# A change to a kernel

A Trainium2 kernel in Tile for eight cores. Each change is traced through the code before it is run; then its result is given, and at the end why.

## The inputs

From the reference program:

~~~python
kernel_name = 'mk_adaln_d1_jaxref_r8_d33931'
~~~

The reference program's inputs, by name, type and shape, before any split over the cores:

~~~text
L0_attn_x: bfloat16 [2, 1024, 256]
L0_attn_weight_qkv: bfloat16 [3072, 256]
L0_attn_weight_proj: bfloat16 [256, 2048]
L0_ffn_SU_ug: bfloat16 [256]
L0_ffn_SU_dp: bfloat16 [1024]
L0_ffn_Wscale_ug: bfloat16 [2048]
L0_ffn_Wscale_dp: bfloat16 [256]
L0_ffn_W_up: bfloat16 [1024, 256]
L0_ffn_W_gate: bfloat16 [1024, 256]
L0_ffn_W_down: bfloat16 [256, 1024]
L0_c: bfloat16 [2, 256]
L0_wmod: bfloat16 [256, 1536]
~~~

## The kernel

This version passes the check below.

~~~python
import contextlib
import numpy as np
import ml_dtypes
import concourse.bass as bass
from concourse import mybir
BF = mybir.dt.bfloat16
F32 = mybir.dt.float32
ALU = mybir.AluOpType
ACTF = mybir.ActivationFunctionType
G8 = [list(range(8))]
SCALE = 1.0 / float(np.sqrt(128.0))
def input_shard_spec():
    all8 = ("core_a", "core_b", "hbm")
    grp = ("core_b", "hbm")
    return {
        "L0_attn_x": ("core_a", None, None),
        "L0_c": ("core_a", None),
        "L0_attn_weight_qkv": (grp, None),
        "L0_attn_weight_proj": (None, grp),
        "L0_ffn_W_up": (all8, None),
        "L0_ffn_W_gate": (all8, None),
        "L0_ffn_W_down": (all8, None),
    }
def _hadamard(n):
    h = np.ones((1, 1), np.float32)
    while h.shape[0] < n:
        h = np.block([[h, h], [h, -h]])
    return h
def _consts():
    had = _hadamard(128)
    k = np.arange(128)
    mask = np.where(k[None, :] >= k[:, None], 3.0e38, 0.0).astype(np.float32)
    sel = np.zeros((128, 4, 128), np.float32)
    for r in range(8):
        for p in range(16):
            for blk in range(4):
                sel[r * 16 + p, blk, (r // 4) * 64 + blk * 16 + p] = 1.0
    return np.concatenate([mask, had, -had, sel.reshape(128, 512)], axis=1).astype(ml_dtypes.bfloat16)
def kernel(tc, ins, outs):
    nc = tc.nc
    out = outs[0]
    iddram = nc.inline_tensor(np.eye(128, dtype=np.float32).astype(ml_dtypes.bfloat16), name="kident")
    cdram = nc.inline_tensor(_consts(), name="kconsts")
    with contextlib.ExitStack() as es:
        cp = es.enter_context(tc.tile_pool(name="const", bufs=1))
        wk = es.enter_context(tc.tile_pool(name="work", bufs=2))
        wo = es.enter_context(tc.tile_pool(name="wo", bufs=3))
        ep = es.enter_context(tc.tile_pool(name="ep", bufs=1))
        pp = es.enter_context(tc.tile_pool(name="pp", bufs=6))
        psS = es.enter_context(tc.psum_pool(name="psS", bufs=2))
        psO = es.enter_context(tc.psum_pool(name="psO", bufs=4))
        psM = es.enter_context(tc.psum_pool(name="psM", bufs=2))
        ms = contextlib.ExitStack()
        ms.enter_context(tc.manual_schedule())
        def mps(name="m", dt=F32, w=512):
            return psM.tile([128, w], dt, name=name, tag="m")
        def sps(name="s", dt=F32, w=512):
            return psS.tile([128, w], dt, name=name, tag="s")
        def ops(name="o", dt=F32, w=258):
            return psO.tile([128, w], dt, name=name, tag="o")
        xt = cp.tile([128, 8, 256], BF, name="xt")
        xr = ins["L0_attn_x"][0].rearrange("(t p) f -> p t f", p=128)
        cc2 = cp.tile([128, 2], BF, name="cc2")
        ident = cp.tile([128, 128], BF, name="ident")
        wm = cp.tile([128, 2, 1536], BF, name="wm")
        wmr = ins["L0_wmod"].rearrange("(t p) f -> p t f", p=128)
        wq = cp.tile([128, 6, 256], BF, name="wq")
        kc = cp.tile([128, 896], BF, name="kc")
        mask = kc[:, 0:128]
        had = kc[:, 128:256]
        nhad = kc[:, 256:384]
        sel = kc[:, 384:896].rearrange("p (b t) -> p b t", b=4)
        rows = cp.tile([14, 128], BF, name="rows")
        wug = cp.tile([128, 2, 256], BF, name="wug")
        wdn = cp.tile([32, 1024], BF, name="wdn")
        wp = cp.tile([128, 2, 512], BF, name="wp")
        nc.sync.dma_start(out=xt[:, 0:2, :], in_=xr[:, 0:2, :])
        nc.sync.dma_start(out=cc2[:], in_=ins["L0_c"][0].rearrange("(t p) -> p t", p=128))
        nc.sync.dma_start(out=xt[:, 2:4, :], in_=xr[:, 2:4, :])
        nc.sync.dma_start(out=ident[:], in_=iddram[:, :])
        nc.sync.dma_start(out=wq[:], in_=ins["L0_attn_weight_qkv"].rearrange("(t p) f -> p t f", p=128))
        nc.sync.dma_start(out=wm[:, :, 0:512], in_=wmr[:, :, 0:512])
        nc.sync.dma_start(out=xt[:, 4:8, :], in_=xr[:, 4:8, :])
        nc.sync.dma_start(out=kc[:], in_=cdram[:, :])
        nc.sync.dma_start(out=wm[:, :, 512:1536], in_=wmr[:, :, 512:1536])
        nc.sync.dma_start(out=rows[0:8, :], in_=ins["L0_ffn_SU_dp"].rearrange("(t f) -> t f", f=128))
        nc.sync.dma_start(out=rows[8:10, :], in_=ins["L0_ffn_SU_ug"].rearrange("(t f) -> t f", f=128))
        nc.sync.dma_start(out=rows[10:12, :], in_=ins["L0_ffn_Wscale_dp"].rearrange("(t f) -> t f", f=128))
        pid = nc.sync.partition_id()
        ws = ins["L0_ffn_Wscale_ug"].rearrange("(u t f) -> u t f", u=2, f=128)
        nc.sync.dma_start(out=rows[12:14, :], in_=ws[:, bass.ds(pid, 1), :].rearrange("u t f -> (u t) f"))
        nc.sync.dma_start(out=wp[:], in_=ins["L0_attn_weight_proj"].rearrange("(t p) f -> p t f", p=128))
        nc.sync.dma_start(out=wug[:, 0, :], in_=ins["L0_ffn_W_up"][:, :])
        nc.sync.dma_start(out=wug[:, 1, :], in_=ins["L0_ffn_W_gate"][:, :])
        nc.sync.dma_start(out=wdn[:], in_=ins["L0_ffn_W_down"][:, :])
        wrm = cp.tile([128, 512], BF, name="wrm")
        nc.vector.memset(wrm[:], 0.0)
        tl = cp.tile([128, 1], F32, name="tl")
        nc.scalar.activation(tl[:], wrm[:, 0:1], ACTF.Tanh)
        vS = cp.tile([128, 8, 130], BF, name="vS")
        nc.vector.memset(vS[:, :, 128:130], 1.0)
        wps = mps("warm")
        def warm(n, w=512):
            for _ in range(n):
                nc.tensor.matmul(wps[:, 0:w], lhsT=wrm[:, 0:128], rhs=wrm[:, 0:w], start=True, stop=True)
        warm(9)
        stats = cp.tile([128, 8, 6], F32, name="stats")
        mv = cp.tile([128, 8, 2], F32, name="mv")
        rstd = cp.tile([128, 8], F32, name="rstd")
        ve = cp.tile([128, 8], F32, name="ve")
        nhalf = cp.tile([128, 8], F32, name="nhalf")
        nc.gpsimd.memset(nhalf[:], -0.5)
        nmr = cp.tile([128, 8], F32, name="nmr")
        xn = cp.tile([128, 8, 256], BF, name="xn")
        hT = cp.tile([128, 2, 1024], BF, name="hT")
        qT = cp.tile([128, 8, 4, 128], BF, name="qT")
        kT = cp.tile([128, 1024], BF, name="kT")
        wqT = cp.tile([128, 2, 768], BF, name="wqT")
        modT = cp.tile([128, 12], F32, name="modT")
        g1a = cp.tile([128, 2], F32, name="g1a")
        def ln_stats(j, n=2):
            for t in range(2 * j, 2 * j + n):
                nc.vector.bn_stats(stats[:, t, :], xt[:, t, :])
            for t in range(2 * j, 2 * j + n):
                nc.vector.bn_aggr(mv[:, t, :], stats[:, t, :])
            s = slice(2 * j, 2 * j + n)
            nc.vector.tensor_scalar(ve[:, s], mv[:, s, 1], 1e-5, None, ALU.add)
            nc.gpsimd.tensor_tensor(rstd[:, s], ve[:, s], nhalf[:, s], ALU.pow)
        def norm_dve(t):
            nc.vector.tensor_scalar(xn[:, t, :], xt[:, t, :], mv[:, t, 0:1], rstd[:, t:t + 1], ALU.subtract, ALU.mult)
        def norm_act(t):
            nc.vector.scalar_tensor_tensor(nmr[:, t:t + 1], mv[:, t, 0:1], -1.0, rstd[:, t:t + 1], ALU.mult, ALU.mult)
            nc.scalar.activation(xn[:, t, :], xt[:, t, :], ACTF.Identity, scale=rstd[:, t:t + 1], bias=nmr[:, t:t + 1])
        def ln_transpose(j):
            p0 = ops("xT", BF, 256)
            p1 = ops("xT", BF, 256)
            for u in range(2):
                for f, ps in ((0, p0), (1, p1)):
                    nc.tensor.transpose(ps[:, u * 128:u * 128 + 128], xn[:, 2 * j + u, f * 128:f * 128 + 128], ident[:])
            nc.scalar.activation(hT[:, 0, j * 256:j * 256 + 256], p0[:], ACTF.Identity, scale=g1a[:, 0:1], bias=modT[:, 0:1])
            nc.vector.tensor_scalar(hT[:, 1, j * 256:j * 256 + 256], p1[:], g1a[:, 1:2], modT[:, 1:2], ALU.mult, ALU.add)
        def k_half(hf):
            tok = slice(hf * 512, hf * 512 + 512)
            ps = ops("k", F32, 512)
            for t in range(2):
                nc.tensor.matmul(ps[:], lhsT=wqT[:, t, 512:640], rhs=hT[:, t, tok], start=(t == 0), stop=(t == 1))
            nc.scalar.copy(kT[:, tok], ps[:])
        def q_half(hf, h):
            tok = slice(hf * 512, hf * 512 + 512)
            ps = ops("q", F32, 512)
            for t in range(2):
                nc.tensor.matmul(ps[:], lhsT=wqT[:, t, h * 128:h * 128 + 128], rhs=hT[:, t, tok], start=(t == 0), stop=(t == 1))
            dst = qT[:, 4 * hf:4 * hf + 4, h, :]
            src = ps[:].rearrange("p (b q) -> p b q", b=4)
            if hf == 0 or h != 3:
                nc.scalar.copy(dst, src)
            else:
                nc.vector.tensor_copy(dst, src)
        def v_half(hf):
            ps = ops("v", F32, 512)
            for m in range(4):
                for t in range(2):
                    nc.tensor.matmul(ps[:, m * 128:m * 128 + 128], lhsT=hT[:, t, hf * 512 + m * 128:hf * 512 + m * 128 + 128], rhs=wqT[:, t, 640:768], start=(t == 0), stop=(t == 1))
            nc.vector.tensor_copy(vS[:, 4 * hf:4 * hf + 4, 0:128], ps[:].rearrange("p (m d) -> p m d", m=4))
        ln_stats(0)
        ch = cp.tile([128, 2], F32, name="ch")
        nc.vector.tensor_scalar(ch[:], cc2[:], 0.5, None, ALU.mult)
        th = cp.tile([128, 2], F32, name="th")
        nc.scalar.activation(th[:], cc2[:], ACTF.Tanh, scale=0.5)
        scT = cp.tile([128, 2], BF, name="scT")
        nc.vector.scalar_tensor_tensor(scT[:], th[:], 1.0, ch[:], ALU.add, ALU.mult)
        ps = mps("mod1")
        ln_stats(1)
        pws = []
        for t in range(2):
            pw = sps("wt", BF, 768)
            for m in range(6):
                nc.tensor.transpose(pw[:, m * 128:m * 128 + 128], wq[:, m, t * 128:t * 128 + 128], ident[:])
            pws.append(pw)
        norm_act(1)
        norm_dve(0)
        nc.scalar.copy(wqT[:, 0, :], pws[0][:])
        for o in range(4):
            for t in range(2):
                nc.tensor.matmul(ps[:, o:o + 1], lhsT=wm[:, t, o * 128:o * 128 + 128], rhs=scT[:, t:t + 1], start=(t == 0), stop=(t == 1))
        norm_dve(2)
        norm_dve(3)
        nc.vector.tensor_scalar(g1a[:], ps[:, 2:4], 1.0, None, ALU.add)
        nc.vector.tensor_copy(modT[:, 0:4], ps[:, 0:4])
        nc.vector.tensor_copy(wqT[:, 1, :], pws[1][:])
        ln_transpose(0)
        warm(1)
        ln_transpose(1)
        warm(1)
        ln_stats(2)
        ln_stats(3)
        for t in range(4, 8):
            norm_dve(t)
        k_half(0)
        q_half(0, 0)
        q_half(0, 1)
        q_half(0, 2)
        q_half(0, 3)
        v_half(0)
        ln_transpose(2)
        ln_transpose(3)
        vec = cp.tile([128, 14], F32, name="vec")
        def t_vec():
            ps = mps("vt", BF, 16)
            nc.tensor.transpose(ps[:, 0:14], rows[:], ident[0:14, 0:14])
            nc.vector.tensor_copy(vec[:], ps[:, 0:14])
        def clamp_gate(dst, src, tmp):
            nc.gpsimd.tensor_scalar(tmp, src, 0.0, 2.0, ALU.is_ge, ALU.mult)
            nc.gpsimd.tensor_scalar(tmp, tmp, -1.0, None, ALU.add)
            nc.gpsimd.tensor_tensor(dst, src, tmp, ALU.mult)
            nc.gpsimd.tensor_scalar(dst, dst, 0.25, None, ALU.max)
            nc.gpsimd.tensor_tensor(dst, dst, tmp, ALU.mult)
        def diag(dst, col):
            nc.gpsimd.tensor_tensor(dst, ident[:], col.broadcast_to([128, 128]), ALU.mult)
        gate = cp.tile([128, 12], F32, name="gate")
        gtmp = cp.tile([128, 12], F32, name="gtmp")
        dga = cp.tile([128, 2, 128], BF, name="dga")
        pay = cp.tile([128, 784], BF, name="pay")
        nc.vector.memset(pay[:, 780:784], 0.0)
        def t_mod():
            ps = mps("mod2")
            for o in range(4, 12):
                for t in range(2):
                    nc.tensor.matmul(ps[:, o:o + 1], lhsT=wm[:, t, o * 128:o * 128 + 128], rhs=scT[:, t:t + 1], start=(t == 0), stop=(t == 1))
            nc.vector.tensor_copy(modT[:, 4:12], ps[:, 4:12])
            clamp_gate(gate[:, 4:12], modT[:, 4:12], gtmp[:, 4:12])
            for t in range(2):
                diag(dga[:, t, :], gate[:, 4 + t:5 + t])
        def t_payx():
            gw = wk.tile([128, 6], F32, name="gw")
            nc.gpsimd.tensor_scalar(gw[:, 0:2], modT[:, 8:10], 1.0, None, ALU.add)
            nc.gpsimd.tensor_copy(gw[:, 2:4], modT[:, 6:8])
            nc.gpsimd.tensor_tensor(gw[:, 4:6], gate[:, 10:12], vec[:, 10:12], ALU.mult)
            nc.gpsimd.tensor_copy(pay[:, 768:774], gw[:])
            nc.gpsimd.tensor_tensor(pay[:, 774:780], gw[:], pay[:, 768:774], ALU.subtract)
        wpT = cp.tile([128, 4, 256], BF, name="wpT")
        def t_wp(pr):
            ps = mps("wpt")
            for h in range(2):
                for t in range(2):
                    nc.tensor.matmul(ps[:, h * 256 + t * 128:h * 256 + t * 128 + 128], lhsT=wp[:, t, (2 * pr + h) * 128:(2 * pr + h) * 128 + 128], rhs=dga[:, t, :], start=True, stop=True)
            nc.scalar.copy(wpT[:, 2 * pr:2 * pr + 2, :], ps[:].rearrange("p (h f) -> p h f", h=2))
        dg = cp.tile([128, 2, 128], BF, name="dg")
        wt1 = cp.tile([128, 2, 256], BF, name="wt1")
        wd1 = cp.tile([128, 256], BF, name="wd1")
        bt = [cp.tile([128, 8, 32], F32, name="bt%d" % s) for s in range(4)]
        wall = cp.tile([128, 8, 784], BF, name="wall")
        def t_dg():
            for u in range(2):
                diag(dg[:, u, :], vec[:, 12 + u:13 + u])
        def t_wt1():
            ps = mps("wt1p")
            for t in range(2):
                for u in range(2):
                    nc.tensor.matmul(ps[:, t * 256 + u * 128:t * 256 + u * 128 + 128], lhsT=wug[:, u, t * 128:t * 128 + 128], rhs=dg[:, u, :], start=True, stop=True)
            nc.scalar.copy(wt1[:], ps[:].rearrange("p (t f) -> p t f", t=2))
        def t_wdt():
            ps = mps("wdt", BF, 256)
            for b in range(8):
                nc.tensor.transpose(ps[:, b * 32:b * 32 + 32], wdn[:, b * 128:b * 128 + 128], ident[0:32, 0:32])
            nc.vector.tensor_copy(wd1[:], ps[:])
        def t_wh():
            ps = mps("wh")
            for a in range(2):
                for t in range(2):
                    nc.tensor.matmul(ps[:, a * 256:a * 256 + 256], lhsT=(nhad if a == 1 and t == 1 else had), rhs=wt1[:, t, :], start=(t == 0), stop=(t == 1))
            for a in range(2):
                nc.vector.tensor_scalar(pay[:, a * 256:a * 256 + 256], ps[:, a * 256:a * 256 + 256], vec[:, 8 + a:9 + a], 1.0 / 16.0, ALU.mult, ALU.mult)
        def t_wdh():
            ps = mps("wdh", F32, 256)
            nc.tensor.matmul(ps[:], lhsT=had, rhs=wd1[:], start=True, stop=True)
            nc.vector.tensor_scalar(bt[0][:].rearrange("p b o -> p (b o)"), ps[:], 1.0 / 32.0, None, ALU.mult)
            for s in range(3):
                src = bt[s][:].rearrange("p (a c d) o -> p c a (d o)", c=2, d=1 << s)
                dst = bt[s + 1][:].rearrange("p (a c d) o -> p c a (d o)", c=2, d=1 << s)
                nc.gpsimd.tensor_tensor(dst[:, 0], src[:, 0], src[:, 1], ALU.add)
                nc.gpsimd.tensor_tensor(dst[:, 1], src[:, 0], src[:, 1], ALU.subtract)
            nc.gpsimd.tensor_tensor(pay[:, 512:768].rearrange("p (b o) -> p b o", b=8), bt[3][:], vec[:, 0:8].unsqueeze(2).broadcast_to([128, 8, 32]), ALU.mult)
        def exch(dst, src, **pat):
            with tc.collective(replica_groups=G8, shared_outs=[dst], sems=1) as cc:
                (recv,) = cc.sems
                inc = cc.remote_dma_broadcast_einops(dst, src, remote_sem=recv, **pat)
                cc.wait_inc(recv, inc, acquire=[dst])
        def t_wgather():
            exch(wall[:], pay[:], repeat="R p f -> S p R f")
        GB = cp.tile([128, 256], F32, name="GB")
        gcol = cp.tile([128, 2, 4, 64], BF, name="gcol")
        mx = cp.tile([128, 2, 4], F32, name="mx")
        def t_gcol():
            nc.vector.tensor_tensor(mx[:], wall[:, 0:8:4, 768:772], wall[:, 0:8:4, 774:778], ALU.add)
            for b in range(2):
                for hl in range(2):
                    nc.gpsimd.tensor_copy(gcol[:, b, 2 * hl:2 * hl + 2], wall[:, 4 * b, 772 + 6 * hl:774 + 6 * hl].unsqueeze(2).broadcast_to([128, 2, 64]))
        def t_GB():
            ps = mps("gb", F32, 256)
            for b in range(2):
                for t in range(2):
                    for hl in range(2):
                        nc.tensor.matmul(ps[64 * b:64 * b + 64, t * 128:t * 128 + 128], lhsT=gcol[:, b, 2 * hl + t, :], rhs=ident[:], start=(hl == 0), stop=(hl == 1))
            nc.scalar.copy(GB[:], ps[:])
        rl = cp.tile([128, 8, 4], F32, name="rl")
        part = [cp.tile([128, 4, 256], BF, name="part%d" % c) for c in range(2)]
        rec = [cp.tile([128, 1024], BF, name="rec%d" % c) for c in range(2)]
        order = [3, 0, 1, 4, 2, 5, 6, 7]
        units = []
        for i in order:
            ks = list(range(i))
            ks.insert((i + 1) // 2, i)
            for n, k in enumerate(ks):
                units.append((i, k, n == 0, n == len(ks) - 1))
        P = {}
        O = {}
        def emit_qk(u):
            i, k, first, last = units[u]
            s = sps()
            nc.tensor.matmul(s[:], lhsT=kT[:, k * 128:k * 128 + 128], rhs=qT[:, i].rearrange("p h q -> p (h q)"), start=True, stop=True)
            p = pp.tile([128, 4, 128], BF, name="p", tag="p")
            nc.scalar.activation(p[:].rearrange("p h q -> p (h q)"), s[:], ACTF.Exp, scale=SCALE)
            if k == i:
                nc.vector.tensor_tensor(p[:], p[:], mask.unsqueeze(1).broadcast_to([128, 4, 128]), ALU.min)
            P[u] = p
        def emit_pv(u):
            i, k, first, last = units[u]
            if first:
                O[i] = [ops(), ops()]
            p = P.pop(u)
            for h in range(4):
                o = O[i][h // 2]
                nc.tensor.matmul(o[:, (h % 2) * 129:(h % 2) * 129 + 129], lhsT=p[:, h, :], rhs=vS[:, k, 0:129], start=(first and h % 2 == 0), stop=(last and h % 2 == 1), skip_group_check=True)
            if last:
                on = wo.tile([128, 4, 128], BF, name="on", tag="on")
                for j in range(2):
                    ov = O[i][j][:].rearrange("p (h d) -> p h d", h=2)
                    nc.vector.reciprocal(rl[:, i, 2 * j:2 * j + 2], ov[:, :, 128])
                    nc.vector.tensor_tensor(on[:, 2 * j:2 * j + 2, :], ov[:, :, 0:128], rl[:, i, 2 * j:2 * j + 2].unsqueeze(2).broadcast_to([128, 2, 128]), ALU.mult)
                return on
        def emit_tr(i, on):
            pt = mps("oT", BF)
            for h in range(4):
                nc.tensor.transpose(pt[:, h * 128:h * 128 + 128], on[:, h, :], ident[:])
            ot = wk.tile([128, 4, 128], BF, name="ot", tag="ot")
            nc.vector.tensor_copy(ot[:].rearrange("p h q -> p (h q)"), pt[:])
            return ot
        def emit_proj(i, ot):
            pj = mps("pj", F32, 256)
            for h in range(4):
                nc.tensor.matmul(pj[:], lhsT=ot[:, h, :], rhs=wpT[:, h, :], start=(h == 0), stop=(h == 3))
            nc.vector.scalar_tensor_tensor(part[i // 4][:, i % 4, :], xt[:, i, :], 0.25, pj[:], ALU.mult, ALU.add)
        def finish_last(i, on):
            ots = []
            for j in range(2):
                pt = mps("oT", BF, 256)
                for h in range(2):
                    nc.tensor.transpose(pt[:, h * 128:h * 128 + 128], on[:, 2 * j + h, :], ident[:])
                ot = wk.tile([128, 2, 128], BF, name="otl", tag="otl")
                (nc.scalar.copy if j == 0 else nc.vector.tensor_copy)(ot[:].rearrange("p h q -> p (h q)"), pt[:])
                ots.append(ot)
            pj = ops("pj", F32, 256)
            for h in range(4):
                nc.tensor.matmul(pj[:], lhsT=ots[h // 2][:, h % 2, :], rhs=wpT[:, h, :], start=(h == 0), stop=(h == 3))
            nc.vector.scalar_tensor_tensor(part[i // 4][:, i % 4, :], xt[:, i, :], 0.25, pj[:], ALU.mult, ALU.add)
        okc = cp.tile([128, 8, 4], F32, name="okc")
        oks = cp.tile([128, 1], F32, name="oks")
        okb = cp.tile([128, 1], BF, name="okb")
        onec = cp.tile([128, 128], BF, name="onec")
        nc.gpsimd.memset(onec[:], 1.0)
        def check_sums():
            nc.vector.tensor_scalar(okc[:], rl[:], 1e-20, None, ALU.is_ge)
            nc.vector.scalar_tensor_tensor(okc[:], rl[:], 1e20, okc[:], ALU.is_le, ALU.mult)
            nc.vector.reduce_sum(oks[:], okc[:].rearrange("p b h -> p (b h)"), axis=mybir.AxisListType.X)
            nc.vector.tensor_copy(okb[:], oks[:])
        badf = cp.tile([128, 1], BF, name="badf")
        def count_bad():
            pc = ops("cnt", F32, 2)
            nc.tensor.matmul(pc[:, 0:1], lhsT=onec[:], rhs=okb[:], start=True, stop=True)
            nc.vector.tensor_scalar(badf[:], pc[:, 0:1], 4095.5, None, ALU.is_lt)
        def put_flag(yo):
            nc.gpsimd.tensor_copy(yo[:, 256:258], badf[:].broadcast_to([128, 2]))
        class Ffn:
            def __init__(self, c):
                self.c = c
            def sel(self):
                px = mps("x1", F32, 256)
                rv = rec[self.c][:].rearrange("p (b f) -> p b f", b=4)
                for b in range(4):
                    nc.tensor.matmul(px[:], lhsT=sel[:, b, :], rhs=rv[:, b, :], start=(b == 0), stop=(b == 3))
                st = wk.tile([128, 6], F32, name="st", tag="st")
                m2 = wk.tile([128, 4], F32, name="m2", tag="m2")
                nc.vector.bn_stats(st[:], px[:])
                nc.vector.bn_aggr(m2[:, 0:2], st[:])
                nc.vector.tensor_scalar(m2[:, 3:4], m2[:, 1:2], 1e-5, None, ALU.add)
                nc.gpsimd.tensor_tensor(m2[:, 2:3], m2[:, 3:4], nhalf[:, 0:1], ALU.pow)
                self.px, self.m2 = px, m2
            def norm(self):
                px, m2 = self.px, self.m2
                self.xn2 = wk.tile([128, 256], BF, name="xn2", tag="xn2")
                nc.vector.tensor_scalar(self.xn2[:], px[:], m2[:, 0:1], m2[:, 2:3], ALU.subtract, ALU.mult)
            def copy_x1(self):
                self.x1 = wk.tile([128, 256], F32, name="x1", tag="x1")
                nc.scalar.copy(self.x1[:], self.px[:])
            def tr(self):
                pts = [mps("x2T", BF, 128), ops("x2T", BF, 128)]
                for t in range(2):
                    nc.tensor.transpose(pts[t][:], self.xn2[:, t * 128:t * 128 + 128], ident[:])
                self.h2 = wk.tile([128, 2, 128], BF, name="h2", tag="h2")
                for t in range(2):
                    for b in range(2):
                        wx = mx[:, b, :]
                        src = pts[t][:, b * 64:b * 64 + 64]
                        dst = self.h2[:, t, b * 64:b * 64 + 64]
                        if t == 0:
                            nc.scalar.activation(dst, src, ACTF.Identity, scale=wx[:, t:t + 1], bias=wx[:, 2 + t:3 + t])
                        else:
                            nc.vector.tensor_scalar(dst, src, wx[:, t:t + 1], wx[:, 2 + t:3 + t], ALU.mult, ALU.add)
                self.copy_x1()
                self.gT = wk.tile([128, 8, 128], BF, name="gT", tag="gT")
            def _ug(self, dst, n, off):
                for r in range(2):
                    for t in range(2):
                        nc.tensor.matmul(dst[:, r * 128:r * 128 + 128], lhsT=wall[:, 2 * n + r, t * 256 + off:t * 256 + off + 128], rhs=self.h2[:, t, :], start=(t == 0), stop=(t == 1))
            def gate_mm(self, n):
                self.pg = sps("pg", F32, 256)
                self._ug(self.pg, n, 128)
            def gate(self, n):
                self.gate_mm(n)
                self.gate_act()
            def gate_act(self):
                self.sg = wo.tile([128, 256], F32, name="sg", tag="sg")
                nc.scalar.activation(self.sg[:], self.pg[:], ACTF.Silu)
            def up(self, n):
                pu = ops("pu", F32, 256)
                self._ug(pu, n, 0)
                nc.vector.tensor_tensor(self.gT[:, 2 * n:2 * n + 2, :].rearrange("p r q -> p (r q)"), self.sg[:], pu[:], ALU.mult)
            def down(self, n):
                if n == 0:
                    self.py = ops("py", F32, 256)
                py = self.py
                for k in (2 * n, 2 * n + 1):
                    nc.tensor.matmul(py[:].rearrange("p (r o) -> p r o", r=8), lhsT=self.gT[:, k, :], rhs=wall[:, :, 512 + k * 32:544 + k * 32], start=(k == 0), stop=(k == 7))
            def fin(self):
                    py = self.py
                    y1 = wk.tile([128, 256], F32, name="y1", tag="y1")
                    nc.vector.tensor_tensor(y1[:], py[:], GB[:], ALU.mult)
                    self.yo = wk.tile([128, 258], BF, name="yo", tag="yo")
                    eng = nc.gpsimd if self.c == 0 else nc.vector
                    eng.tensor_tensor(self.yo[:, 0:256], y1[:], self.x1[:], ALU.add)
            def gather(self, flag=False):
                c = self.c
                w = 258 if flag else 256
                ev = ep.tile([128, 8, w], BF, name="ev%d" % c, tag="ev%d" % c)
                exch(ev[:], self.yo[:, 0:w], repeat="R p f -> S p R f")
                for b in range(2):
                    dst = out[b, c * 512:c * 512 + 512, :].rearrange("(q r) f -> q r f", r=8)
                    nc.sync.dma_start(out=dst, in_=ev[b * 64:b * 64 + 64, :, 0:256])
                return ev
        fa, fb = Ffn(0), Ffn(1)
        nu = len(units)
        todo = {u: [] for u in range(nu + 12)}
        def at(u, f):
            todo[u].append(f)
        at(0, lambda: k_half(1))
        at(0, lambda: q_half(1, 0))
        at(1, t_vec)
        at(1, t_mod)
        at(1, t_dg)
        at(1, lambda: q_half(1, 1))
        at(2, lambda: q_half(1, 2))
        at(3, lambda: q_half(1, 3))
        at(3, lambda: v_half(1))
        at(4, t_wdt)
        at(5, lambda: t_wp(0))
        at(6, lambda: t_wp(1))
        at(7, t_wdh)
        at(9, t_wt1)
        at(10, t_payx)
        at(11, t_wh)
        at(13, t_wgather)
        at(27, t_gcol)
        at(27, fa.sel)
        at(28, fa.norm)
        at(30, t_GB)
        at(31, fa.tr)
        emit_qk(0)
        emit_qk(1)
        for u in range(nu):
            if u + 2 < nu:
                emit_qk(u + 2)
            on = emit_pv(u)
            if on is not None:
                i = units[u][0]
                cell = {}
                def f_tr(i=i, on=on, cell=cell):
                    cell["ot"] = emit_tr(i, on)
                def f_pj(i=i, cell=cell):
                    emit_proj(i, cell["ot"])
                if u < nu - 1:
                    at(u + 3, f_tr)
                    at(u + 6, f_pj)
                    if i == 2:
                        at(u + 6, lambda: exch(rec[0][:], part[0][:].rearrange("p b f -> p (b f)"), rearrange="R (p S) f -> S (R p) f"))
                else:
                    last = (lambda: finish_last(i, on),)
            for f in todo[u]:
                f()
        for u in range(nu, nu + 12):
            for f in todo[u]:
                f()
        fa.gate_mm(0)
        last[0]()
        exch(rec[1][:], part[1][:].rearrange("p b f -> p (b f)"), rearrange="R (p S) f -> S (R p) f")
        fa.gate_act()
        fa.up(0)
        fa.gate(1)
        fa.up(1)
        fa.gate(2)
        fa.up(2)
        fa.gate(3)
        fa.up(3)
        for n in range(4):
            fa.down(n)
        fb.sel()
        fa.fin()
        fb.norm()
        for _ in range(4):
            nc.tensor.matmul(fa.px[:], lhsT=wrm[:, 0:128], rhs=wrm[:, 0:256], start=True, stop=True)
        fb.tr()
        check_sums()
        count_bad()
        put_flag(fa.yo)
        ev = fa.gather(flag=True)
        for n in range(4):
            fb.gate(n)
            fb.up(n)
        for n in range(4):
            fb.down(n)
        fb.fin()
        fb.gather()
        flag = cp.tile([1, 8], mybir.dt.int32, name="flag")
        fsum = cp.tile([1, 8], F32, name="fsum")
        nc.gpsimd.tensor_copy(fsum[:], ev[0:1, :, 256])
        for w in (4, 2, 1):
            nc.gpsimd.tensor_tensor(fsum[:, 0:w], fsum[:, 0:w], fsum[:, w:2 * w], ALU.add)
        nc.gpsimd.tensor_copy(flag[:], fsum[:])
        ms.close()
        sl = es.enter_context(tc.tile_pool(name="slow", bufs=2))
        rv = nc.values_load(flag[0:1, 0:1], min_val=0, max_val=8)
        with tc.If(rv > 0, preferred_fallthrough_block=False):
            mk = sl.tile([128, 128], F32, name="mk", tag="mk")
            pm = mps("mk", BF, 128)
            nc.tensor.transpose(pm[:], mask, ident[:])
            nc.vector.tensor_scalar(mk[:], pm[:], 1.5e38, 2.0, ALU.subtract, ALU.mult)
            for i in range(8):
                n = i + 1
                on = wo.tile([128, 4, 128], BF, name="on", tag="on")
                for h in range(4):
                    sc = sl.tile([128, 1024], F32, name="sc", tag="sc")
                    for k0 in range(0, n, 4):
                        w = min(4, n - k0) * 128
                        ps = sps("ss")
                        nc.tensor.matmul(ps[:, 0:w], lhsT=qT[:, i, h, :], rhs=kT[:, k0 * 128:k0 * 128 + w], start=True, stop=True)
                        nc.scalar.copy(sc[:, k0 * 128:k0 * 128 + w], ps[:, 0:w])
                    nc.vector.tensor_tensor(sc[:, i * 128:n * 128], sc[:, i * 128:n * 128], mk[:], ALU.min)
                    rm = sl.tile([128, 2], F32, name="rm", tag="rm")
                    nc.vector.reduce_max(rm[:, 0:1], sc[:, 0:n * 128], axis=mybir.AxisListType.X)
                    nc.vector.tensor_scalar(rm[:, 1:2], rm[:, 0:1], -SCALE, None, ALU.mult)
                    pe = sl.tile([128, 1024], BF, name="pe", tag="pe")
                    nc.scalar.activation(pe[:, 0:n * 128], sc[:, 0:n * 128], ACTF.Exp, scale=SCALE, bias=rm[:, 1:2])
                    pt = sps("pt", BF, 1024)
                    for k in range(n):
                        nc.tensor.transpose(pt[:, k * 128:k * 128 + 128], pe[:, k * 128:k * 128 + 128], ident[:])
                    pq = sl.tile([128, 1024], BF, name="pq", tag="pq")
                    nc.vector.tensor_copy(pq[:, 0:n * 128], pt[:, 0:n * 128])
                    o = ops("os", F32, 129)
                    for k in range(n):
                        nc.tensor.matmul(o[:], lhsT=pq[:, k * 128:k * 128 + 128], rhs=vS[:, k, 0:129], start=(k == 0), stop=(k == n - 1))
                    rs = sl.tile([128, 1], F32, name="rs", tag="rs")
                    nc.vector.reciprocal(rs[:], o[:, 128:129])
                    nc.vector.tensor_scalar(on[:, h, :], o[:, 0:128], rs[:], None, ALU.mult)
                emit_proj(i, emit_tr(i, on))
            for c in range(2):
                exch(rec[c][:], part[c][:].rearrange("p b f -> p (b f)"), rearrange="R (p S) f -> S (R p) f")
            for f in (Ffn(0), Ffn(1)):
                f.sel()
                f.norm()
                f.tr()
                for n in range(4):
                    f.gate(n)
                    f.up(n)
                for n in range(4):
                    f.down(n)
                f.fin()
                f.gather()
~~~

## The check

Each version is built for the chip and then run in the instruction-level simulator with its race detector on. The run must end, and the outputs must be finite and agree with the reference within bounds. A version can fail by a data race, a semaphore race, a deadlock, NaN or inf, wrong values, a read of memory that it has not written, or a refusal by the build. The simulator fills memory that was never written with NaN and refuses most reads of bytes that still belong to an earlier tile. Tile gives a tile its slot at its first write; tiles of one tag take their slots in the order in which the code first writes them, while other ready work may be reordered; a deadlock over slots is found when the kernel is built.

## Change 1, to the kernel above

~~~diff
--- before.py
+++ after.py
@@ -202,8 +202,6 @@
         q_half(0, 2)
         q_half(0, 3)
         v_half(0)
-        ln_transpose(2)
-        ln_transpose(3)
         vec = cp.tile([128, 14], F32, name="vec")
         def t_vec():
             ps = mps("vt", BF, 16)
@@ -354,7 +352,7 @@
         def finish_last(i, on):
             ots = []
             for j in range(2):
-                pt = mps("oT", BF, 256)
+                pt = (mps if j == 0 else ops)("oT", BF, 256)
                 for h in range(2):
                     nc.tensor.transpose(pt[:, h * 128:h * 128 + 128], on[:, 2 * j + h, :], ident[:])
                 ot = wk.tile([128, 2, 128], BF, name="otl", tag="otl")
@@ -439,6 +437,7 @@
             def down(self, n):
                 if n == 0:
                     self.py = ops("py", F32, 256)
+                    self.yo = wk.tile([128, 258], BF, name="yo", tag="yo")
                 py = self.py
                 for k in (2 * n, 2 * n + 1):
                     nc.tensor.matmul(py[:].rearrange("p (r o) -> p r o", r=8), lhsT=self.gT[:, k, :], rhs=wall[:, :, 512 + k * 32:544 + k * 32], start=(k == 0), stop=(k == 7))
@@ -446,7 +445,6 @@
                     py = self.py
                     y1 = wk.tile([128, 256], F32, name="y1", tag="y1")
                     nc.vector.tensor_tensor(y1[:], py[:], GB[:], ALU.mult)
-                    self.yo = wk.tile([128, 258], BF, name="yo", tag="yo")
                     eng = nc.gpsimd if self.c == 0 else nc.vector
                     eng.tensor_tensor(self.yo[:, 0:256], y1[:], self.x1[:], ALU.add)
             def gather(self, flag=False):
@@ -487,6 +485,8 @@
         at(31, fa.tr)
         emit_qk(0)
         emit_qk(1)
+        ln_transpose(2)
+        ln_transpose(3)
         for u in range(nu):
             if u + 2 < nu:
                 emit_qk(u + 2)
@@ -521,25 +521,28 @@
         fa.up(2)
         fa.gate(3)
         fa.up(3)
+        check_sums()
         for n in range(4):
             fa.down(n)
         fb.sel()
+        count_bad()
         fa.fin()
         fb.norm()
-        for _ in range(4):
-            nc.tensor.matmul(fa.px[:], lhsT=wrm[:, 0:128], rhs=wrm[:, 0:256], start=True, stop=True)
+        def keep(n):
+            for _ in range(n):
+                nc.tensor.matmul(fa.px[:], lhsT=wrm[:, 0:128], rhs=wrm[:, 0:256], start=True, stop=True)
+        keep(14)
         fb.tr()
-        check_sums()
-        count_bad()
-        put_flag(fa.yo)
-        ev = fa.gather(flag=True)
+        keep(5)
+        fa.gather()
         for n in range(4):
             fb.gate(n)
             fb.up(n)
         for n in range(4):
             fb.down(n)
+        put_flag(fb.yo)
         fb.fin()
-        fb.gather()
+        ev = fb.gather(flag=True)
         flag = cp.tile([1, 8], mybir.dt.int32, name="flag")
         fsum = cp.tile([1, 8], F32, name="fsum")
         nc.gpsimd.tensor_copy(fsum[:], ev[0:1, :, 256])
~~~

### Trace

1. The diff, hunk by hunk.
 - `ln_transpose(2)` and `ln_transpose(3)` move from before `vec` to after `emit_qk(1)`. They touch tag "o" of psO, `hT[:, :, 512:1024]`, and the PE, ACT and DVE queues.
 - In `finish_last`, the second `pt` comes from psO (tag "o", 4 slots) instead of psM (tag "m", 2 slots).
 - `self.yo` is now named in `down(0)` instead of `fin`, in pool wk, tag "yo", 2 slots.
 - `check_sums()` moves before the `down` loop of `fa`, and `count_bad()` moves after `fb.sel()`.
 - Four filler matmuls into `fa.px` become `keep(14)` before `fb.tr()` and `keep(5)` after it.
 - The flag now rides on `fb.yo` and `fb.gather(flag=True)`, and `fa.gather()` is 256 wide.

2. Moved transposes: does anything read the upper half of `hT`, `kT` or `qT` too early? The order is `[3, 0, 1, 4, ...]`. For i=3, `ks` is [0,1,2] with 3 inserted at index 2, giving [0,1,3,2]. `emit_qk(0)` and `emit_qk(1)` read `kT` columns 0 to 255 and `qT[:, 3]`, which `k_half(0)` and `q_half(0, h)` wrote. The first reader of `hT[:, :, 512:]` is `at(0, lambda: k_half(1))`, which runs inside the loop after both calls. Closed.

3. Do the moved calls tangle the slots? In tag "o" the order remains: `v_half(0)`, four "xT" tiles, then `O[3]`. In tag "s", the two `pws` tiles were evacuated by `nc.scalar.copy(wqT[:, 0, :]...)` and `nc.vector.tensor_copy(wqT[:, 1, :]...)` before `ln_transpose(0)`, so two slots serve units 0 and 1. On ACT, the two Exps now precede the `hT` activations and need only qk 0 and 1, which come ahead of the transposes on PE. No cycle here.

4. `finish_last`: what holds psO at that point? `O[7]` holds two slots, which the `reciprocal` and `tensor_tensor` of the last `emit_pv` release. The second `pt` and then `pj` make four at most. A bf16 256-wide tile is 512 bytes, inside one bank. The transpose writes bf16 into a bf16 tile, as before.

5. `yo`: the first write now decides its slot. For `fa` it is `fin`; for `fb` it is `put_flag(fb.yo)`, a GpSimd write of columns 256:258 from SBUF `badf`. Then `fb.fin` on Vector writes 0:256, which is disjoint. `down(0)` has already set `fb.yo`, so the name exists. Two slots hold `fa.yo` and `fb.yo`. `badf` is written by `count_bad()`, earlier in the code. `fa.gather()` sends `self.yo[:, 0:256]` only, so the unwritten tail of `fa.yo` is never read.

6. Flag read: `ev` is now the `[128, 8, 258]` tile of tag "ev1", and `ev[0:1, :, 256]` lies inside it. In the slow path `f.gather()` asks for 256 under the same tag, which is no larger. The sum of eight flags lands in `fsum[:, 0]` as before.

7. `check_sums()` needs all of `rl`. The last `reciprocal` is in `emit_pv(35)`, emitted long before. `count_bad` takes a psO slot beside `fa.py`, giving two of four. Nothing blocks it: `okb` needs only earlier Vector work, and the `is_lt` evacuates the bank.

8. Fillers: which psM slots are live around `fb.tr()`? `mps` always uses `tag="m"`, and psM has `bufs=2`. `fa.sel` at u=27 does `px = mps("x1", F32, 256)` and stores `self.px`. That tile keeps its slot until its last accessor, because release follows all accessors. In the passing code that accessor is the last of the four filler matmuls, which stand before `fb.tr()`.

9. Between u=28 and the end, `t_GB`, `fa.tr`'s x2T, "oT" and "pj" tiles pass one at a time through the other slot. `fb.sel()` then takes it for `fb.px`. So on reaching `fb.tr()`, slot A is `fa.px` and slot B is `fb.px`.

10. `fb.tr()` begins `pts = [mps("x2T", BF, 128), ops("x2T", BF, 128)]`, and `pts[0]` gets a slot at its first transpose. Can slot B be free? `fb.px` is read by `fb.norm` and finally by `self.copy_x1()`, which is emitted in `tr` after the ACT activations that read `pts[0]`. In written order B frees only after `pts[0]` has been written and read.

11. Can slot A be free? In the old code, yes: the four matmuls precede `fb.tr()` on the PE. Now `keep(5)` after `fb.tr()` runs `nc.tensor.matmul(fa.px[:], ...)` again, on the same tile object. The release of `fa.px` therefore depends on PE instructions that stand behind the transpose waiting for the slot. The transpose needs A or B; A needs `keep(5)`, which follows the transpose on the PE; B needs `copy_x1`, which follows the ACT read of that same transpose. This is a cycle.

12. Could reordering open it? The five matmuls depend on nothing in `fb.tr`, and `copy_x1` needs only `fb.px`, so a free scheduler might hoist either. But the whole section sits under `ms.enter_context(tc.manual_schedule())`, closed by `ms.close()` much later, which reads as keeping the written order on each engine. Its body is not printed. With that order nothing frees a third "m" slot.

13. Can the early `warm` use serve as a counterexample? `wps` lives across `warm(1)` after `ln_transpose(1)`, but the only other "m" tile in that span is "mod1", making two. "vt" comes after the last `warm`. So no passing line needs three live "m" tiles.

14. Weighing: the transpose move, the `yo` move, the flag move and the `finish_last` tag all close. The fault is three simultaneous tiles of a two-slot tag at `fb.tr()`, created by `keep(5)` extending the life of `fa.px`. It is met at build time, before any value is computed. The forecast is a deadlock over psM slots; the doubt that remains is whether the builder may hoist the fillers or the copy.

Verdict before the run: it deadlocks (chance of passing: 14 in 100).

### Result

The version deadlocked.

~~~text
concourse.bass_interp.DeadlockException: Deadlock detected!
Tile x2T_1060 (needed by I-1062, InstMatmult from kernel.py::407) is waiting for a slot of tag 'm' of pool 'psM' (bufs=2); all of that tag's slots are held by x1_1027, x1_829.
If the tiles on a line above must be live at the same time, raise bufs= for their tag or give some of them another tag.
Core 0, ins I-1063, InstMatmult from kernel.py::407 deadlocked waiting for instruction I-1062, InstMatmult from kernel.py::407 to start in instruction I-1063
Core 0, ins I-1065, InstActivation from kernel.py::415 deadlocked waiting for instruction I-1062, InstMatmult from kernel.py::407 to complete in instruction I-1065
Core 0, ins I-1066, InstActivation from kernel.py::415 deadlocked waiting for instruction I-1062, InstMatmult from kernel.py::407 to complete in instruction I-1066
Core 0, ins I-1066, InstActivation from kernel.py::415 deadlocked waiting for instruction I-1065, InstActivation from kernel.py::415 to start in instruction I-1066
Core 0, ins I-1067, InstTensorScalarPtr from kernel.py::417 deadlocked waiting for instruction I-1063, InstMatmult from kernel.py::407 to complete in instruction I-1067
Core 0, ins I-1068, InstTensorScalarPtr from kernel.py::417 deadlocked waiting for instruction I-1063, InstMatmult from kernel.py::407 to complete in instruction I-1068
Core 0, ins I-1068, InstTensorScalarPtr from kernel.py::417 deadlocked waiting for instruction I-1067, InstTensorScalarPtr from kernel.py::417 to start in instruction I-1068
Core 0, ins I-1070, InstTensorCopy from kernel.py::403 deadlocked waiting for instruction I-1066, InstActivation from kernel.py::415 to start in instruction I-1070
Core 0, ins I-1072, InstMatmult from kernel.py::533 deadlocked waiting for instruction I-1063, InstMatmult from kernel.py::407 to start in instruction I-1072
Core 0, ins I-1073, InstMatmult from kernel.py::533 deadlocked wai
~~~

## Trying a fix

Step 11 holds. x2T_1060, first written by I-1062, waits for tag 'm' of psM; x1_829 is `fa.px`, held until `keep(5)`, and x1_1027 is `fb.px`, held until `copy_x1`. The repair must end `fa.px` at `keep(14)`; tag "o" has a slot for the later fillers.

~~~diff
--- before.py
+++ after.py
@@ -529,10 +529,10 @@
         fa.fin()
         fb.norm()
-        def keep(n):
+        def keep(n, dst):
             for _ in range(n):
-                nc.tensor.matmul(fa.px[:], lhsT=wrm[:, 0:128], rhs=wrm[:, 0:256], start=True, stop=True)
-        keep(14)
+                nc.tensor.matmul(dst[:], lhsT=wrm[:, 0:128], rhs=wrm[:, 0:256], start=True, stop=True)
+        keep(14, fa.px)
         fb.tr()
-        keep(5)
+        keep(5, ops("keep", F32, 256))
         fa.gather()
         for n in range(4):
~~~

`fa.px` now ends at `keep(14)`, ahead of the transposes on the PE, so x2T gets its psM slot. The new tile is the fourth in tag "o" beside `fa.py`, "cnt" and the second x2T, exactly four; every reader of those three is already emitted and none waits for the fillers. It is written and never read, as `wps` is. The remaining risk is a second fault in the moved flag path, which traces clean. Chance of passing: 88 in 100.

The patched version passed the check.

The pass confirms that ending `fa.px` before the transposes of `fb.tr()` opens the cycle, for the check; the patched version was not run on a chip. No hunk of the change is undone, but the five later fillers occupy an "o" slot. "must end `fa.px` at `keep(14)`" is too strong: another last use ahead of those transposes would do. The moved flag path passed only with the rest, not alone.

## Why change 1 failed

The rule is the check's own, on slots: a tile keeps its slot until all its accessors are done, and a new tile of a full tag waits at its first write. Before the change, the last matmuls into `fa.px` stood ahead of `fb.tr()` on the PE, so its slot came free without anything from that step.

On a chip. The build stops while the instructions are being ordered, so no program exists and nothing reaches a chip.

The trace in hindsight. The forecast was right, and step 11 decided it.

Recounted: there are 36 units, so the last is unit 35 as step 7 has it; `ks` for i=3 is [0,1,3,2]; live "m" tiles at `fb.tr()` would be three against two slots.

Step 12 rested on `manual_schedule`, whose body is not printed. The message bears it out: neither the fillers nor the copy was hoisted. Steps 2 to 7 close other suspicions; the deadlock does not test them, though the patched version keeps those lines and passes.

To carry over. When filler matmuls that reuse an old PSUM tile are added after a later step, count the tiles of that tag live at that step: the old tile keeps its slot until the new last use, and a two-slot tag may have none left for the step in front.
